# A change to a kernel

A Trainium2 kernel in raw Bass. Each change is traced through the code before it is run; then its result is given, and at the end why.

## The inputs

From the reference program:

~~~python
kernel_name = 'mk_adj_resnorm_d4_adj_r2_b1f5b5'
~~~

The reference program's inputs, by name, type and shape:

~~~text
x: float32 [128, 128, 128]
adj: float32 [128, 128, 128]
nodemask: float32 [128, 128]
L0_gnn_W: float32 [128, 128]
L0_gnn_bias: float32 [128]
L0_gnn_prelu_a: float32 []
L1_gnn_weight: float32 [128, 128]
L1_gnn_bias: float32 [128]
L2_gnn_weight: float32 [5, 128, 128]
L2_gnn_w_ih: float32 [384, 128]
L2_gnn_w_hh: float32 [384, 128]
L2_gnn_b_ih: float32 [384]
L2_gnn_b_hh: float32 [384]
L3_gnn_W1: float32 [5, 128, 256]
L3_gnn_b1: float32 [5, 256]
L3_gnn_W2: float32 [5, 256, 128]
L3_gnn_b2: float32 [5, 128]
L3_gnn_fusion_w: float32 [5]
~~~

## The kernel

This version passes the check below. Parts that the changes do not touch are left out, as marked.

~~~python
from contextlib import ExitStack
import concourse.bass as bass
from concourse import mybir
ALU = mybir.AluOpType
ACT = mybir.ActivationFunctionType
F32 = mybir.dt.float32
F32R = mybir.dt.float32r
F16 = mybir.dt.float16
AX_X = mybir.AxisListType.X
P = 128
EPS = 1e-5
RUNS = [[(0, 25)], [(0, 9)], [(0, 1), (9, 6)], [(6, 3), (12, 3)], [(3, 3), (9, 3)]]
SIZES = [sum(n for _, n in runs) for runs in RUNS]
OFFS = [sum(SIZES[:g]) for g in range(len(SIZES))]
SLOTS = sum(SIZES)
NODES = SIZES[0]
# ... lines 17 to 19 left out
def graph_stack_kernel(nc, x, adj, nodemask, w0, bias0, prelu_a, w1, bias1, gw, w_ih, w_hh,
                       b_ih, b_hh, l3_w1, l3_b1, l3_w2, l3_b2, fusion_w, out):
    B, N, D = x.shape
    L = gw.shape[0]
    G4 = 4
    STEPS_A = B // G4
    ITERS = B // (2 * G4)
    GC = 16
    STEPS_C = B // GC
# ... lines 29 to 34 stand in the diff
    GATE = 3 * D
    HC = l3_w1.shape[2] // P
    CS = GC * SLOTS
    SMALL = 6 + NG + NG * HC
    assert N == P and D == P
    an_dram = nc.dram_tensor("an_dram", (B, sum(SQ)), F32, kind="Internal").ap()
    adj_nm = adj.rearrange("s n m -> n s m")
    x_nm = x.rearrange("s n d -> n s d")
    out_nm = out.rearrange("s n d -> n s d")
    ctx = ExitStack()
    with ctx:
        def sem(name):
            return ctx.enter_context(nc.semaphore(name))
        def sb(name, shape, dt=F32, scope=ctx):
            return scope.enter_context(nc.sbuf_tensor(name, shape, dt))
        x2 = sb("x2", [P, B * D])
# ... lines 51 to 55 left out
        bih, bhh = smallT[:, 0:3], smallT[:, 3:6]
        b2T, b1T = smallT[:, 6:6 + NG], smallT[:, 6 + NG:SMALL]
        nbn = sb("nbn", [P, 1])
        brz = sb("brz", [P, 2])
        maskT = sb("maskT", [P, B])
        half = sb("half", [P, GC])
        eps = sb("eps", [P, GC])
        minus = sb("minus", [P, GC])
        wx_hi = sb("wx_hi", [P, L * GATE], F32R)
        wx_lo = sb("wx_lo", [P, L * GATE], F32R)
        wh_hi = sb("wh_hi", [P, GATE], F32R)
        wh_lo = sb("wh_lo", [P, GATE], F32R)
# ... lines 68 to 73 left out
        bank = [psum[:, i * 512:(i + 1) * 512] for i in range(8)]
# ... lines 75 to 82 left out
        adj25 = sb("adj25", [P, NODES * NODES], scope=sa)
        cmp_a = sb("cmp_a", [P, sum(SQ)], scope=sa)
        deg = sb("deg", [P, SLOTS], scope=sa)
# ... lines 86 to 111 left out
        m2 = sb("m2", [P, B // 2 * 2 * SLOTS])
        n2 = sb("n2", [P, B // 2 * 2 * SLOTS])
        X2S = [sb(f"x2s{s}", [P, G4 * D]) for s in range(2)]
# ... lines 115 to 117 left out
        YB = [sb(f"yb{s}", [P, G4 * D]) for s in range(2)]
        STB = [sb(f"stb{s}", [P, G4 * 6]) for s in range(2)]
        MVB = [sb(f"mvb{s}", [P, G4 * 2]) for s in range(2)]
        VEB = [sb(f"veb{s}", [P, G4]) for s in range(2)]
        RSB = [sb(f"rsb{s}", [P, G4]) for s in range(2)]
        sbb = ExitStack()
        A16 = [sb(f"a16_{s}", [P, G4 * N], F16, scope=sbb) for s in range(2)]
        HT = [sb(f"ht{s}", [P, G4 * N], scope=sbb) for s in range(2)]
        HT_HI = [sb(f"hth{s}", [P, G4 * N], F32R, scope=sbb) for s in range(2)]
        HT_LO = [sb(f"htl{s}", [P, G4 * N], F32R, scope=sbb) for s in range(2)]
        PT_HI = [sb(f"pth{s}", [P, G4 * N], F32R, scope=sbb) for s in range(2)]
        PT_LO = [sb(f"ptl{s}", [P, G4 * N], F32R, scope=sbb) for s in range(2)]
        HN_HI = [sb(f"hnh{s}", [P, G4 * D], F16, scope=sbb) for s in range(2)]
        HN_LO = [sb(f"hnl{s}", [P, G4 * D], F16, scope=sbb) for s in range(2)]
        RT = [sb(f"rt{s}", [P, G4 * N], scope=sbb) for s in range(2)]
        ZW = [sb(f"zw{s}", [P, G4 * N], scope=sbb) for s in range(2)]
        ZH = [sb(f"zh{s}", [P, G4 * N], scope=sbb) for s in range(2)]
# ... lines 135 to 141 left out
        YO = sb("yo", [P, 2 * GC * D])
# ... lines 143 to 171 left out
        n2_zero = sem("n2_zero")
# ... lines 173 to 186 left out
        b_ldx, b_lda, b_a16 = sem2("b_ldx"), sem2("b_lda"), sem2("b_a16")
        b_t0, b_h0 = sem2("b_t0"), sem2("b_h0")
        b_hnh, b_hnl, b_hth, b_htl = sem2("b_hnh"), sem2("b_hnl"), sem2("b_hth"), sem2("b_htl")
        b_at, b_ph, b_pl = sem2("b_at"), sem2("b_ph"), sem2("b_pl")
        b_R, b_I, b_Z = sem2("b_R"), sem2("b_I"), sem2("b_Z")
        b_r, b_t1, b_t2, b_z, b_n = sem2("b_r"), sem2("b_t1"), sem2("b_t2"), sem2("b_z"), sem2("b_n")
        b_zh, b_hn, b_q, b_h, b_tp = sem2("b_zh"), sem2("b_hn"), sem2("b_q"), sem2("b_h"), sem2("b_tp")
        b_ye, b_ym = sem2("b_ye"), sem2("b_ym")
        b_y, b_bs, b_mv, b_ve, b_rs, b_x3 = (sem2("b_y"), sem2("b_bs"), sem2("b_mv"), sem2("b_ve"),
                                             sem2("b_rs"), sem2("b_x3"))
# ... lines 197 to 209 left out
        c_out = [sem(f"c_out{i}") for i in range(2)]
# ... lines 211 to 218 left out
        def run_a(eng, role):
# ... lines 220 to 222 left out
            with eng.Fori(2, STEPS_A // 4) as j:
# ... lines 224 to 228 left out
        def run_b(eng, half_step):
            n = len(items)
            def item(i, it):
                at = it + i // n
                if isinstance(at, int) and not 0 <= at < ITERS:
# ... lines 234 to 240 stand in the diff
                    half(j, it)
            half(-1, 0)
            body(0)
# ... lines 244 to 250 stand in the diff
                step(k, lambda lag: 0 <= k - lag < STEPS_C)
        def wait_apart(eng, signal, value):
            eng.wait_ge(w_ident, 2)
            eng.wait_ge(signal, value)
        def slots(t, g):
            return t.rearrange("p (s c) -> p s c", c=SLOTS)[:, :, OFFS[g]:OFFS[g] + SIZES[g]]
        def slots2(lo, g):
            two = psum[:, lo * 512:(lo + 2) * 512].rearrange("p (b x) -> p b x", b=2)[:, :, 0:GC // 2 * SLOTS]
            return two.rearrange("p b (s c) -> p b s c", c=SLOTS)[:, :, :, OFFS[g]:OFFS[g] + SIZES[g]]
        def by_group(lo, g):
            second = 0 < g < NG - 1
            c = GC * (OFFS[g] - NODES) if second else GC * NODES if g else 0
            return bank[lo + second][:, c:c + GC * SIZES[g]]
        def grp(t, g):
            return t[:, GC * OFFS[g]:GC * (OFFS[g] + SIZES[g])]
        def per_graph(ap, g):
            return ap.rearrange("p (s n) -> p s n", n=SIZES[g])
        def cols(t, i):
            return t[:, i * P:(i + 1) * P]
# ... lines 270 to 272 left out
        def _(sp):
# ... lines 274 to 290 left out
            def load_a(k, m, has):
                if not has(0):
                    return
                if not (isinstance(k, int) and k < 4):
                    sp.wait_ge(a_xu, k - 3)
                sp.dma_start(v4(ADJ[m][:, :]), adj_nm[:, bass.ds(k * G4, G4), :]).then_inc(a_ld[m], 16)
                sp.dma_start(v4(X0[m][:, :]), x_nm[:, bass.ds(k * G4, G4), :]).then_inc(a_ld[m], 16)
            for k in range(4):
                load_a(k, k, lambda lag: True)
            sp.dma_start(adj25[:, :].rearrange("s (i j) -> s i j", i=NODES),
                         adj[:, 0:NODES, 0:NODES]).then_inc(w_ld_a25, 16)
# ... lines 302 to 306 left out
            with sp.Fori(1, STEPS_A // 4) as j:
                for m in range(4):
                    load_a(j * 4 + m, m, lambda lag: True)
            def load_b(s, it):
                if not (isinstance(it, int) and it == 0):
                    sp.wait_ge(b_t0[s], it)
                    sp.wait_ge(b_hnl[s], L * it - (L - 1))
                    sp.wait_ge(b_a16[s], it)
                q = it * 2 + s
                sp.dma_start(X2S[s][:, :], x2[:, bass.ds(q * G4 * D, G4 * D)]).then_inc(b_ldx[s], 16)
                sp.dma_start(v4(ADJR[s][:, :]), adj_nm[:, bass.ds(q * G4, G4), :]).then_inc(b_lda[s], 16)
            sp.wait_ge(w_v, W_AN)
            sp.dma_start(an_dram, anT[:, :]).then_inc(an_st, 16)
# ... lines 320 to 326 stand in the diff
            an = [an_dram[:, SQ_OFFS[g]:SQ_OFFS[g] + SQ[g]].rearrange("s (j i) -> j s i", i=SIZES[g])
                  for g in range(NG)]
            for g in range(NG):
                at = 0
                for m0, cnt in RUNS[g]:
                    for par in range(G4):
                        r, c = par * NODES + m0, par * SLOTS + OFFS[g]
                        sp.dma_start(m2v[r:r + cnt, :, c:c + SIZES[g]], an[g][at:at + cnt, par:B:G4, :])\
                          .then_inc(l3_ld, 16)
                    at += cnt
                for par in range(2):
# ... lines 338 to 344 stand in the diff
                for s in range(2):
                    sp.wait_ge(b_x3[s], (k + 1) * G4 * GC // (2 * G4))
                xv = x2[0:NODES, k * GC * D:(k + 1) * GC * D].rearrange("p (q t d) -> p q t d", t=G4, d=D)
                for t in range(G4):
                    sp.dma_start(X3Q[k % 4][t * NODES:(t + 1) * NODES, :].rearrange("p (q d) -> p q d", d=D),
                                 xv[:, :, t, :]).then_inc(c_ldx[k % 4], 16)
            for s in range(2):
                sp.wait_ge(b_t0[s], ITERS)
                sp.wait_ge(b_hnl[s], L * (ITERS - 1) + 1)
                load_c(s)
            for s in range(2):
                sp.wait_ge(b_a16[s], ITERS)
                load_c(2 + s)
            for k in range(STEPS_C + 2):
                if 4 <= k + 2 < STEPS_C:
                    sp.wait_ge(c_xq, k - 1)
                    load_c(k + 2)
                if k >= 2:
                    sp.wait_ge(c_yq, k - 1)
                    for t in range(G4):
                        sp.dma_start(out_nm[0:NODES, (k - 2) * GC + t:(k - 1) * GC:G4, :],
                                     XQ[k % 2][t * NODES:(t + 1) * NODES, :].rearrange("p (q d) -> p q d", d=D))\
                          .then_inc(c_outq[k % 2], 16)
                if 1 <= k <= STEPS_C:
                    sp.wait_ge(c_yoh, 2 * k)
                    sp.wait_ge(c_yop, k)
                    h = (k + 1) % 2
                    sp.dma_start(out_nm[NODES:N, (k - 1) * GC:k * GC, :],
# ... lines 373 to 379 stand in the diff
            nc.gpsimd.memset(ident[:, :], 0.0).then_inc(w_ident, 1)
            pool.wait_ge(w_ident, 1)
            nc.gpsimd.affine_select(out=ident[:, :], in_=ident[:, :], compare_op=ALU.not_equal, fill=1.0,
                                    base=0, pattern=[[-1, P]], channel_multiplier=1).then_inc(w_ident, 1)
            nc.gpsimd.memset(half[:, :], -0.5).then_inc(w_consts, 1)
# ... lines 385 to 393 left out
            def rstd(mv, ve, rs, n, s_mv, at, s_ve, s_rs):
                pool.wait_ge(s_mv, at)
                nc.gpsimd.tensor_tensor(ve[:, :], mv.rearrange("p (s t) -> p s t", t=2)[:, :, 1],
                                        eps[:, 0:n], ALU.add).then_inc(s_ve, 1)
                pool.wait_ge(s_ve, at)
                nc.gpsimd.tensor_tensor(rs, ve[:, :], half[:, 0:n], ALU.pow).then_inc(s_rs, 1)
            def step_a(k, m, has):
                p = m % 2
                if has(1):
# ... lines 403 to 405 left out
                    nc.gpsimd.tensor_tensor(WS0[(m - 1) % 2][:, :], UP[:, :], X0[(m - 1) % 4][:, :], ALU.add)\
                      .then_inc(a_xu, 1)
                if has(2):
                    rstd(MV0[p][:, :], VE0, RS0[p][:, :], G4, a_mv0, k - 1, a_ve0, a_rs0)
                if has(4):
                    rstd(MV1[p][:, :], VE1, RS1[p][:, :], G4, a_mv1, k - 3, a_ve1, a_rs1)
                    nc.gpsimd.tensor_tensor(NM1[p][:, :], MV1[p][:, 0:2 * G4:2], minus[:, 0:G4], ALU.mult)\
                      .then_inc(a_nmn, 1)
                    pool.wait_ge(a_rs1, k - 3)
                    pool.wait_ge(a_nmn, k - 3)
                    nc.gpsimd.tensor_tensor(NM1[p][:, :], NM1[p][:, :], RS1[p][:, :], ALU.mult)\
# ... lines 417 to 427 stand in the diff
                    pool.wait_ge(b_hth[s], n1)
                    if l == 0:
                        pool.wait_ge(b_h0[s], it + 1)
                    nc.gpsimd.tensor_tensor(HT_LO[s][:, :], HT[s][:, :], HT_HI[s][:, :].bitcast(F32),
                                            ALU.subtract).then_inc(b_htl[s], 1)
                if prev:
                    s, l, it = prev
                    n1 = it * L + l + 1
# ... lines 436 to 460 stand in the diff
                    nc.gpsimd.tensor_tensor(yo, x3, MVC[:, 2 * c0:2 * c1:2].unsqueeze(2).to_broadcast([P, ON_POOL, D]),
                                            ALU.subtract).then_inc(c_dev, 1)
                    pool.wait_ge(c_dev, k)
                    nc.gpsimd.tensor_tensor(yo, yo, RSC[:, c0:c1].unsqueeze(2).to_broadcast([P, ON_POOL, D]),
                                            ALU.mult).then_inc(c_yop, 1)
                if has(2):
                    pool.wait_ge(c_mvq, k - 1)
                    nc.gpsimd.tensor_tensor(VEQ[0:QN, :], MVQ[0:QN, 1:2 * QUADS:2], eps[0:QN, 0:QUADS], ALU.add)\
# ... lines 469 to 472 left out
                if has(0):
# ... lines 474 to 477 left out
                    rstd(MVC[:, h * GC * 2:(h + 1) * GC * 2], VEC, RSC[:, h * GC:(h + 1) * GC], GC,
# ... lines 479 to 481 left out
        def _(act):
            act.wait_ge(w_tr, 1)
            nc.scalar.activation(maskT[:, :], bank[5][:, 0:P], ACT.Copy).then_inc(w_ev, 1)
            nc.scalar.activation(wT[:, 0:3 * P], bank[6][:, 0:3 * P], ACT.Copy).then_inc(w_ev, 1)
            nc.scalar.activation(wT[:, 3 * P:7 * P], bank[4][:, :], ACT.Copy).then_inc(w_ev, 1)
            nc.scalar.activation(wT[:, 7 * P:8 * P], bank[5][:, P:2 * P], ACT.Copy).then_inc(w_ev, 1)
            nc.scalar.activation(smallT[:, :], bank[5][:, 2 * P:2 * P + SMALL], ACT.Copy).then_inc(w_ev, 1)
            nc.scalar.activation(wh_hi[:, :], bank[7][:, 0:3 * P], ACT.Copy).then_inc(w_hi, 1)
            for l in range(L):
                act.wait_ge(w_prod, l + 1)
                nc.scalar.activation(wx_hi[:, l * GATE:(l + 1) * GATE], bank[l][:, 0:GATE], ACT.Copy)\
                  .then_inc(w_hi, 1)
            act.wait_ge(w_v, W_FMX)
            nc.scalar.activation(fw[:, :], fw[:, :], ACT.Exp, bias=fmx[:, 0:1], accum_out=fsum[:, 0:1])\
              .then_inc(w_exp, 1)
            def step_a(k, m, has):
# ... lines 498 to 502 left out
                if has(0):
# ... lines 504 to 506 left out
                    nc.scalar.activation(ADJT[m][:, :], bank[0][:, :], ACT.Copy).then_inc(a_adjT, 1)
                if has(3):
                    act.wait_ge(a_y1, k - 2)
                    nc.scalar.activation(YT1[:, :], bank[3][:, :], ACT.Copy).then_inc(a_yT1, 1)
                if has(1):
                    if has(2):
                        act.wait_ge(a_w0, k - 1)
                    nc.scalar.activation(UN[:, :], bank[2][:, :], ACT.Relu, scale=-1.0).then_inc(a_un, 1)
                if has(0):
                    act.wait_ge(a_y0, k + 1)
                    nc.scalar.activation(YT0[:, :], bank[1][:, :], ACT.Copy).then_inc(a_yT0, 1)
                if has(5):
                    wait_apart(act, a_nm1, k - 4)
                    p = (m - 5) % 2
                    for i in range(G4):
                        last = nc.scalar.activation(x2[:, bass.ds(((k - 5) * G4 + i) * D, D)],
                                                    cols(WS1[p], i), ACT.Identity,
                                                    bias=NM1[p][:, i:i + 1], scale=RS1[p][:, i:i + 1])
# ... lines 525 to 549 stand in the diff
                    nc.scalar.activation(RT[s][:, :], bank[4 * s][:, :], ACT.Sigmoid,
                                         bias=brz[:, 0:1]).then_inc(b_r[s], 1)
# ... lines 552 to 573 stand in the diff
            def apply_c(k, some):
                h = k % 2
                for i in some:
                    c = h * GC + i
                    last = nc.scalar.activation(YO[:, c * D:(c + 1) * D],
                                                x2[:, (k * GC + i) * D:(k * GC + i + 1) * D],
                                                ACT.Identity, bias=NMC[:, c:c + 1], scale=RSC[:, c:c + 1])
                last.then_inc(c_yoh, 1)
            def step_c(k, has):
# ... lines 583 to 589 stand in the diff
                    nc.scalar.activation(SP_T[:, :].rearrange("p (b x) -> p b x", b=2),
                                         psum[:, 2 * 512:4 * 512].rearrange("p (b x) -> p b x", b=2)[:, :, 0:CS // 2],
                                         ACT.Copy).then_inc(c_st, 1)
                if has(1):
                    act.wait_ge(c_n, k)
                    nc.scalar.activation(TN[0:2 * SLOTS, :], psum[0:2 * SLOTS, 6 * 512:8 * 512], ACT.Copy)\
                      .then_inc(c_tn, 1)
                if has(0):
                    act.wait_ge(c_h[0], k + 1)
                    for g in range(NG):
                        last = nc.scalar.activation(grp(HID[0], g), by_group(0, g), ACT.Relu,
                                                    bias=b1T[:, g * HC:g * HC + 1])
                    last.then_inc(c_rh[0], 1)
                if has(1):
                    act.wait_ge(c_o, k)
                    ov = OT[:, :].rearrange("p (b s c) -> p b s c", b=2, c=NODES)
                    oa = OA[:, :].rearrange("p (b s c) -> p b s c", b=2, c=ADDED)
                    for g in range(NG):
                        c = OFFS[g] - NODES
                        nc.scalar.activation(oa[:, :, :, c:c + SIZES[g]] if g else ov, slots2(2, g), ACT.Relu,
                                             bias=nwb2[:, g:g + 1], scale=nw[:, g:g + 1]).then_inc(c_ro, 1)
                    apply_c(k - 1, range(ON_ACT // 2, ON_ACT))
                if has(0):
                    act.wait_ge(c_t, k + 1)
                    for g in TT_ON_ACT:
                        last = nc.scalar.activation(slots(TT[:, :], g), per_graph(by_group(4, g), g), ACT.Copy)
                    last.then_inc(c_tt, 1)
            for s in range(2):
                act.wait_ge(b_tp[s], ITERS * L)
            run_c(step_c)
        @block.vector
        def _(dve):
            def norm(tile, st, mv, n, s_in, at, s_bs, s_mv):
                wait_apart(dve, s_in, at)
                for i in range(n):
                    last = nc.vector.bn_stats(st[:, 6 * i:6 * i + 6], tile[:, i * D:(i + 1) * D])
                last.then_inc(s_bs, 1)
                wait_apart(dve, s_bs, at)
                for i in range(n):
                    last = nc.vector.bn_aggr(mv[:, 2 * i:2 * i + 2], st[:, 6 * i:6 * i + 6])
                last.then_inc(s_mv, 1)
            def apply(dst, tile, mv, rs, n, s_rs, at, s_out):
                dve.wait_ge(s_rs, at)
                for i in range(n):
                    last = nc.vector.tensor_scalar(dst(i), tile[:, i * D:(i + 1) * D], mv[:, 2 * i:2 * i + 1],
                                                   rs[:, i:i + 1], ALU.subtract, ALU.mult)
                last.then_inc(s_out, 1)
            dve.wait_ge(w_hi, 1)
            nc.vector.tensor_tensor(wh_lo[:, :], bank[7][:, 0:3 * P], wh_hi[:, :].bitcast(F32),
                                    ALU.subtract).then_inc(w_lo, 1)
            for l in range(L):
                dve.wait_ge(w_hi, l + 2)
                sl = slice(l * GATE, (l + 1) * GATE)
                nc.vector.tensor_tensor(wx_lo[:, sl], bank[l][:, 0:GATE], wx_hi[:, sl].bitcast(F32),
                                        ALU.subtract).then_inc(w_lo, 1)
            dve.wait_ge(w_ld_bias, 16 * 5)
            dve.wait_ge(w_zero, 3)
            nc.vector.tensor_scalar(nalpha[:, :], alpha[:, :], -1.0, None, ALU.mult).then_inc(w_bias, 1)
# ... lines 648 to 652 left out
            for i in range(2):
                nc.vector.tensor_tensor(v4(bias_kn[i][32:33, :]),
                                        bias_in[i][32:33, :].unsqueeze(1).to_broadcast([1, G4, D]),
                                        bias_hi[i][32:33, :].bitcast(F32).unsqueeze(1).to_broadcast([1, G4, D]),
                                        ALU.subtract).then_inc(w_bias, 1)
# ... lines 658 to 684 left out
            for g in range(NG):
                last = nc.vector.tensor_reduce(deg[:, OFFS[g]:OFFS[g] + SIZES[g]], ca[g], AX_X, ALU.add)
            link(last)
            link(nc.vector.tensor_scalar(deg0[:, :], deg[:, :], 0.0, None, ALU.is_equal))
            link(nc.vector.tensor_tensor(deg[:, :], deg[:, :], deg0[:, :], ALU.add))
            link(nc.vector.tensor_scalar(deg0[:, :], deg0[:, :], -1.0, 1.0, ALU.mult, ALU.add))
            dve.wait_ge(w_pow, 1)
            link(nc.vector.tensor_tensor(dinv[:, :], dinv[:, :], deg0[:, :], ALU.mult))
            an = [anT[:, SQ_OFFS[g]:SQ_OFFS[g] + SQ[g]].rearrange("s (j i) -> s j i", i=SIZES[g])
                  for g in range(NG)]
            for g in range(NG):
                d = dinv[:, OFFS[g]:OFFS[g] + SIZES[g]]
                last = nc.vector.tensor_tensor(an[g], ca[g].rearrange("s i j -> s j i"),
                                               d.unsqueeze(1).to_broadcast([P, SIZES[g], SIZES[g]]), ALU.mult)
            link(last)
            for g in range(NG):
                d = dinv[:, OFFS[g]:OFFS[g] + SIZES[g]]
                last = nc.vector.tensor_tensor(an[g], an[g],
                                               d.unsqueeze(2).to_broadcast([P, SIZES[g], SIZES[g]]), ALU.mult)
# ... lines 704 to 706 left out
            link(nc.vector.tensor_scalar(nw[:, :], fw[:, :], fsum[:, 0:1], None, ALU.mult))
            link(nc.vector.tensor_tensor(nwb2[:, :], nw[:, :], b2T[:, :], ALU.mult))
            assert count[0] == W_ALL
            def step_a(k, m, has):
                if has(1):
                    dve.wait_ge(a_un, k)
                    dve.wait_ge(a_xu, k)
                    nc.vector.scalar_tensor_tensor(WS0[(m - 1) % 2][:, :], UN[:, :], nalpha[:, 0:1],
                                                   WS0[(m - 1) % 2][:, :], ALU.mult, ALU.add).then_inc(a_w0, 1)
                if has(2):
                    p = m % 2
                    apply(lambda i: cols(X1[(m - 2) % 4], i), WS0[p], MV0[p], RS0[p], G4, a_rs0, k - 1, a_x1)
                if has(3):
# ... lines 720 to 723 left out
                    nc.vector.tensor_tensor(WS1[p][:, :], bank[4][:, :], X1[(m - 3) % 4][:, :], ALU.add)\
                      .then_inc(a_w1, 1)
                if has(1):
                    p = (m - 1) % 2
                    norm(WS0[p], ST0, MV0[p], G4, a_w0, k, a_bs0, a_mv0)
                if has(3):
# ... lines 730 to 738 stand in the diff
                    nc.vector.tensor_scalar(A16[s][:, :], ADJR[s][:, :], 0.0, None, ALU.not_equal)\
                      .then_inc(b_a16[s], 1)
# ... lines 741 to 769 stand in the diff
                    dve.wait_ge(b_ph[s], n1)
                    nc.vector.tensor_tensor(PT_LO[s][:, :], bank[4 * s + 3][:, :],
                                            PT_HI[s][:, :].bitcast(F32), ALU.subtract).then_inc(b_pl[s], 1)
# ... lines 773 to 799 stand in the diff
                    h = (k + 1) % 2
                    wait_apart(dve, c_rs, k)
                    nc.vector.scalar_tensor_tensor(NMC[:, h * GC:(h + 1) * GC],
                                                   MVC[:, h * GC * 2:(h + 1) * GC * 2:2], -1.0,
                                                   RSC[:, h * GC:(h + 1) * GC], ALU.mult, ALU.mult)\
                      .then_inc(c_nm, 1)
                if has(2):
# ... lines 807 to 810 left out
                    nc.vector.tensor_tensor(xq[0:QN, :], bank[0][0:QN, :], X3Q[(k - 2) % 4][0:QN, :], ALU.add)\
                      .then_inc(c_xq, 1)
                    wait_apart(dve, c_xq, k - 1)
                    for i in range(QUADS):
                        last = nc.vector.bn_stats(STQ[0:QN, 6 * i:6 * i + 6], xq[0:QN, i * D:(i + 1) * D])
                    last.then_inc(c_bsq, 1)
                    wait_apart(dve, c_bsq, k - 1)
                    for i in range(QUADS):
                        last = nc.vector.bn_aggr(MVQ[0:QN, 2 * i:2 * i + 2], STQ[0:QN, 6 * i:6 * i + 6])
                    last.then_inc(c_mvq, 1)
                if has(0):
                    for s in range(2):
                        dve.wait_ge(b_x3[s], (k + 1) * G4 * GC // (2 * G4))
                    for i in range(GC):
                        last = nc.vector.bn_stats(STC[:, 6 * i:6 * i + 6], x2[:, (k * GC + i) * D:(k * GC + i + 1) * D])
# ... lines 826 to 830 left out
                    for i in range(GC):
                        c = k % 2 * GC + i
                        last = nc.vector.bn_aggr(MVC[:, 2 * c:2 * c + 2], STC[:, 6 * i:6 * i + 6])
                    last.then_inc(c_mv, 1)
                if has(2):
                    xq = XQ[k % 2]
                    wait_apart(dve, c_rsq, k - 1)
                    for i in range(QUADS):
                        last = nc.vector.tensor_scalar(xq[0:QN, i * D:(i + 1) * D], xq[0:QN, i * D:(i + 1) * D],
                                                       MVQ[0:QN, 2 * i:2 * i + 1], RSQ[0:QN, i:i + 1],
                                                       ALU.subtract, ALU.mult)
                    last.then_inc(c_yq, 1)
                if has(0):
                    dve.wait_ge(c_h[1], k + 1)
                    for g in range(NG):
                        last = nc.vector.tensor_scalar(grp(HID[1], g), by_group(6, g),
                                                       b1T[:, g * HC + 1:g * HC + 2], 0.0, ALU.add, ALU.max)
                    last.then_inc(c_rh[1], 1)
                if has(1):
# ... lines 850 to 852 left out
                    for done, (n0, cnt, at) in enumerate(ADDS):
                        if done == ADDS_FREE:
                            dve.wait_ge(c_add, (k - 1) * len(ADDS) + done)
                        nc.vector.tensor_tensor(ov[:, :, n0:n0 + cnt], ov[:, :, n0:n0 + cnt],
                                                oa[:, :, at:at + cnt], ALU.add).then_inc(c_add, 1)
# ... lines 858 to 864 left out
        def _(pe):
# ... lines 866 to 890 left out
            def step_a(k, m, has):
# ... lines 892 to 903 left out
                if has(3):
                    mp = (m - 3) % 4
                    pe.wait_ge(a_x1, k - 2)
                    four(bank[3], lambda i: cols(X1[mp], i), lambda i: cols(ADJT[mp], i), a_y1)
                if has(0):
                    pe.wait_ge(a_adjT, k + 1)
                    four(bank[1], lambda i: cols(X0[m], i), lambda i: cols(ADJT[m], i), a_y0)
                if has(3):
# ... lines 912 to 914 left out
                    four(bank[4], lambda i: cols(YT1, i), lambda i: w1_sb[:, :], a_z1, bias_kn[1])
            run_a(pe, step_a)
            W2 = 2 * SLOTS
            def support(k):
                pe.wait_ge(c_ldx[k % 4], 16 * G4 * (k // 4 + 1))
                w4 = G4 * SLOTS
                for q in range(QUADS):
                    c = q % 2 * w4
                    last = mm(bank[2 + q // 2][:, c:c + w4], X3Q[k % 4][0:QN, q * D:(q + 1) * D],
                              m2[0:QN, (k * QUADS + q) * w4:(k * QUADS + q + 1) * w4], start=True, stop=True)
                last.then_inc(c_s, 1)
            def hi_passes(dst, w_h, w_l, col, h, start):
                mm(dst[:, :], w_h[:, col:col + P], h[:, :], start=start, stop=False)
                mm(dst[:, :], w_l[:, col:col + P], h[:, :], start=False, stop=False)
            def lo_pass(dst, w_h, col, lo, stop):
                return mm(dst[:, :], w_h[:, col:col + P], lo[:, :], start=False, stop=stop)
            def start(s, it):
                pe.wait_ge(b_ldx[s], 16 * it + 16)
                if not (isinstance(it, int) and it == 0):
                    pe.wait_ge(b_h[s], it * L)
                for i in range(G4):
                    last = nc.tensor.transpose(cols(bank[4 * s + 2], i), cols(X2S[s], i), ident[:, :])
                last.then_inc(b_t0[s], 1)
            def half_b(cur, prev, nxt, tails):
                if cur:
                    s, l, it = cur
                    n0 = it * L + l
                    n1 = n0 + 1
                    first = isinstance(n0, int) and n0 == 0
                    g = l * GATE
                    b_r0, b_z1, b_n2, b_m3 = bank[4 * s:4 * s + 4]
                    pe.wait_ge(b_hth[s], n1)
                    if not first:
                        pe.wait_ge(b_z[s], n0)
                    hi_passes(b_z1, wh_hi, wh_lo, P, HT_HI[s], True)
                    if l == 0:
                        pe.wait_ge(b_a16[s], it + 1)
                    if not first:
                        pe.wait_ge(b_t2[s], n0)
                    pe.wait_ge(b_hnh[s], n1)
# ... lines 955 to 980 stand in the diff
                    s, l, it = prev
                    if not cur:
                        pe.wait_ge(l3_ld, 16 * L3_LOADS)
                        pe.wait_ge(b_h[0], ITERS * L)
                        pe.wait_ge(b_t2[0], ITERS * L)
                        support(0)
                    pe.wait_ge(b_h[s], it * L + l + 1)
                    for i in range(G4):
                        last = nc.tensor.transpose(cols(bank[4 * s], i), cols(HT[s], i), ident[:, :])
# ... lines 990 to 997 stand in the diff
            def step_c(k, has):
                if has(2):
                    pe.wait_ge(c_add, (k - 1) * len(ADDS))
                    for q in range(QUADS):
# ... lines 1002 to 1015 left out
                def hid(c, lo):
                    for g in range(NG):
                        last = mm(by_group(lo, g), v1[:, (g * HC + c) * P:(g * HC + c + 1) * P],
                                  slots(SP_T[:, :], g), start=True, stop=True)
                    last.then_inc(c_h[c], 1)
                if has(0):
                    pe.wait_ge(c_st, k + 1)
                    if k == 0:
                        pe.wait_ge(b_ye[0], ITERS)
                        pe.wait_ge(b_z[0], ITERS * L)
# ... lines 1026 to 1028 left out
                if has(1):
                    pe.wait_ge(c_tn, k)
                    for i in range(PAIRS):
                        c = i % (PAIRS // 2) * W2
                        last = mm(bank[2 + i // (PAIRS // 2)][:, c:c + W2], TN[0:W2, i * P:(i + 1) * P],
                                  n2[0:W2, ((k - 1) * PAIRS + i) * W2:((k - 1) * PAIRS + i + 1) * W2],
                                  start=True, stop=True)
                    last.then_inc(c_o, 1)
                if has(0):
                    if k == 0:
                        pe.wait_ge(b_h[1], ITERS * L)
                        pe.wait_ge(b_t2[1], ITERS * L)
                    hid(1, 6)
                    if k == 0:
                        pe.wait_ge(b_ye[1], ITERS)
                        pe.wait_ge(b_z[1], ITERS * L)
# ... lines 1045 to 1048 left out
                                      grp(HID[c], g), start=c == 0 and g < 2, stop=c == HC - 1 and g >= NG - 2,
                                      skip_group_check=True)
                    last.then_inc(c_t, 1)
            run_c(step_c)
W_BRZ, W_FMX, W_DEG, W_AN, W_ALL = 2, 4, 9, 13, 16
# ... lines 1054 to 1059 stand in the diff
        'L3_gnn_W2', 'L3_gnn_b2', 'L3_gnn_fusion_w']
def kernel(**inputs):
    import numpy as _np
    import concourse.bacc as _bacc
    from concourse import mybir as _mybir
# ... lines 1065 to 1078 left out
~~~

## The check

Each version is built for the chip and then run in the instruction-level simulator with its race detector on. The run must end, and the outputs must be finite and agree with the reference within bounds. A version can fail by a data race, a semaphore race, a deadlock, NaN or inf, wrong values, a read of memory that it has not written, or a refusal by the build. The simulator fills memory that was never written with NaN and refuses most reads of bytes that still belong to an earlier tile.

## Change 1, to the kernel above

~~~diff
--- before.py
+++ after.py
@@ -29,6 +29,7 @@
     PAIRS = GC // 2
     QUADS = GC // G4
     QN = G4 * NODES
+    ROWS_LO = 32
     ADDED = SLOTS - NODES
     ON_POOL = 8
     ON_ACT = GC - ON_POOL
@@ -234,7 +235,7 @@
                     return None
                 return (*items[i % n], at)
             def half(j, it):
-                tails = [t if t and t[1] == L - 1 else None for t in (item(j - d, it) for d in (2, 3, 4, 5))]
+                tails = [t if t and t[1] == L - 1 else None for t in (item(j - d, it) for d in range(9))]
                 half_step(item(j, it), item(j - 1, it), item(j + 1, it), tails)
             def body(it):
                 for j in range(n):
@@ -244,7 +245,7 @@
             with eng.Fori(1, ITERS - 1) as it:
                 body(it)
             body(ITERS - 1)
-            for j in range(5):
+            for j in range(8):
                 half(n + j, ITERS - 1)
         def run_c(step):
             for k in range(STEPS_C + 2):
@@ -320,7 +321,9 @@
             sp.wait_ge(a_x2, STEPS_A)
             for s in range(2):
                 load_b(s, 0)
-            sp.wait_ge(n2_zero, 4)
+            for s in range(2):
+                load_b(s, 1)
+            sp.wait_ge(n2_zero, 2 * ZERO_PARTS)
             sp.wait_ge(an_st, 16)
             n2v = n2[:, :].rearrange("p (q c) -> p q c", c=2 * SLOTS)
             m2v = m2[:, :].rearrange("p (q c) -> p q c", c=G4 * SLOTS)
@@ -338,7 +341,7 @@
                     r = par * SLOTS + OFFS[g]
                     sp.dma_start(n2v[r:r + SIZES[g], :, r:r + SIZES[g]], an[g][:, par:B:2, :])\
                       .then_inc(l3_ld, 16)
-            with sp.Fori(1, ITERS) as it:
+            with sp.Fori(2, ITERS) as it:
                 for s in range(2):
                     load_b(s, it)
             def load_c(k):
@@ -373,7 +376,7 @@
                                  YO[NODES:N, h * GC * D:(h + 1) * GC * D].rearrange("p (s d) -> p s d", s=GC))\
                       .then_inc(c_out[h], 16)
             for i in range(2):
-                sp.wait_ge(c_out[i], 16 * (STEPS_C // 2))
+                sp.wait_ge(c_out[i], 32 * (STEPS_C // 2))
                 sp.wait_ge(c_outq[i], 16 * G4 * (STEPS_C // 2))
         @block.gpsimd
         def _(pool):
@@ -417,11 +420,14 @@
                       .then_inc(a_nm1, 1)
             run_a(pool, step_a)
             pool.wait_ge(a_x2, STEPS_A)
-            for h in range(2):
-                w = B // 2 * SLOTS
-                nc.gpsimd.memset(n2[:, h * w:(h + 1) * w], 0.0).then_inc(n2_zero, 1)
-                nc.gpsimd.memset(m2[:, h * w:(h + 1) * w], 0.0).then_inc(n2_zero, 1)
+            def zero_part(part):
+                w = B * SLOTS // ZERO_PARTS
+                nc.gpsimd.memset(n2[:, part * w:(part + 1) * w], 0.0).then_inc(n2_zero, 1)
+                nc.gpsimd.memset(m2[:, part * w:(part + 1) * w], 0.0).then_inc(n2_zero, 1)
             def half_b(cur, prev, nxt, tails):
+                if tails[6]:
+                    s, l, it = tails[6]
+                    rstd(MVB[s][:, :], VEB[s], RSB[s][:, :], G4, b_mv[s], it + 1, b_ve[s], b_rs[s])
                 if cur:
                     s, l, it = cur
                     n1 = it * L + l + 1
@@ -436,25 +442,27 @@
                     pool.wait_ge(b_z[s], n1)
                     nc.gpsimd.tensor_tensor(ZH[s][:, :], ZW[s][:, :], HT[s][:, :], ALU.mult)\
                       .then_inc(b_zh[s], 1)
-                if tails[0]:
-                    s, l, it = tails[0]
+                    if isinstance(it, int) and it == 0 and 2 * l + s < ZERO_PARTS:
+                        zero_part(2 * l + s)
+                if tails[3]:
+                    s, l, it = tails[3]
+                    q = it * 2 + s
+                    wait_apart(pool, b_ym[s], it + 1)
+                    nc.gpsimd.tensor_tensor(YB[s][:, :], YB[s][:, :], x2[:, bass.ds(q * G4 * D, G4 * D)],
+                                            ALU.add).then_inc(b_y[s], 1)
+                if tails[2]:
+                    s, l, it = tails[2]
                     q = it * 2 + s
                     wait_apart(pool, b_ye[s], it + 1)
                     nc.gpsimd.tensor_tensor(v4(YB[s][:, :]), v4(YB[s][:, :]),
                                             maskT[:, bass.ds(q * G4, G4)].unsqueeze(2).to_broadcast([P, G4, D]),
                                             ALU.mult).then_inc(b_ym[s], 1)
-                    wait_apart(pool, b_ym[s], it + 1)
-                    nc.gpsimd.tensor_tensor(YB[s][:, :], YB[s][:, :], x2[:, bass.ds(q * G4 * D, G4 * D)],
-                                            ALU.add).then_inc(b_y[s], 1)
-                if tails[2]:
-                    s, l, it = tails[2]
-                    rstd(MVB[s][:, :], VEB[s], RSB[s][:, :], G4, b_mv[s], it + 1, b_ve[s], b_rs[s])
             run_b(pool, half_b)
             def step_c(k, has):
                 if has(1):
                     wait_apart(pool, c_rs, k)
                     if k >= 3:
-                        pool.wait_ge(c_out[(k + 1) % 2], 16 * ((k - 1) // 2))
+                        pool.wait_ge(c_out[(k + 1) % 2], 32 * ((k - 1) // 2))
                     c0, c1 = (k + 1) % 2 * GC + ON_ACT, (k + 1) % 2 * GC + GC
                     yo = YO[:, c0 * D:c1 * D].rearrange("p (s d) -> p s d", d=D)
                     x3 = x2[:, ((k - 1) * GC + ON_ACT) * D:k * GC * D].rearrange("p (s d) -> p s d", d=D)
@@ -525,25 +533,25 @@
                     last.then_inc(a_x2, 1)
             run_a(act, step_a)
             def half_b(cur, prev, nxt, tails):
-                if tails[0]:
-                    s, l, it = tails[0]
-                    act.wait_ge(b_tp[s], it * L + L)
-                    nc.scalar.activation(YB[s][:, :], bank[4 * s][:, :], ACT.Copy).then_inc(b_ye[s], 1)
                 if prev:
                     s, l, it = prev
                     act.wait_ge(b_Z[s], it * L + l + 1)
                     nc.scalar.activation(ZW[s][:, :], bank[4 * s + 1][:, :], ACT.Sigmoid,
                                          bias=brz[:, 1:2]).then_inc(b_z[s], 1)
+                    act.wait_ge(b_t2[s], it * L + l + 1)
+                    nc.scalar.activation(bank[4 * s + 2][:, :], RT[s][:, :], ACT.Tanh, bias=nbn[:, 0:1], scale=-1.0)\
+                      .then_inc(b_n[s], 1)
                 if cur:
                     s, l, it = cur
                     act.wait_ge(b_at[s], it * L + l + 1)
                     nc.scalar.activation(PT_HI[s][:, :], bank[4 * s + 3][:, :], ACT.Copy)\
                       .then_inc(b_ph[s], 1)
-                if prev:
-                    s, l, it = prev
-                    act.wait_ge(b_t2[s], it * L + l + 1)
-                    nc.scalar.activation(bank[4 * s + 2][:, :], RT[s][:, :], ACT.Tanh, bias=nbn[:, 0:1], scale=-1.0)\
-                      .then_inc(b_n[s], 1)
+                if nxt and nxt[1] == 0:
+                    s, l, it = nxt
+                    act.wait_ge(b_ldx[s], 16 * it + 16)
+                    if not (isinstance(it, int) and it == 0):
+                        act.wait_ge(b_at[s], it * L)
+                    nc.scalar.activation(HN_HI[s][:, :], X2S[s][:, :], ACT.Copy).then_inc(b_hnh[s], 1)
                 if cur:
                     s, l, it = cur
                     act.wait_ge(b_R[s], it * L + l + 1)
@@ -552,22 +560,24 @@
                 if nxt:
                     s, l, it = nxt
                     if l == 0:
-                        act.wait_ge(b_ldx[s], 16 * it + 16)
-                        if not (isinstance(it, int) and it == 0):
-                            act.wait_ge(b_at[s], it * L)
-                        nc.scalar.activation(HN_HI[s][:, :], X2S[s][:, :], ACT.Copy).then_inc(b_hnh[s], 1)
                         act.wait_ge(b_t0[s], it + 1)
                         nc.scalar.activation(HT_HI[s][:, :], bank[4 * s + 2][:, :], ACT.Copy)\
                           .then_inc(b_hth[s], 1)
-                        if not (isinstance(it, int) and it == 0):
-                            act.wait_ge(b_tp[s], it * L)
-                        nc.scalar.activation(HT[s][:, :], bank[4 * s + 2][:, :], ACT.Copy).then_inc(b_h0[s], 1)
                     else:
                         act.wait_ge(b_h[s], it * L + l)
                         nc.scalar.activation(HT_HI[s][:, :], HT[s][:, :], ACT.Copy).then_inc(b_hth[s], 1)
                         act.wait_ge(b_tp[s], it * L + l)
                         nc.scalar.activation(HN_HI[s][:, :], bank[4 * s][:, :], ACT.Copy)\
                           .then_inc(b_hnh[s], 1)
+                if tails[1]:
+                    s, l, it = tails[1]
+                    act.wait_ge(b_tp[s], it * L + L)
+                    nc.scalar.activation(YB[s][:, :], bank[4 * s][:, :], ACT.Copy).then_inc(b_ye[s], 1)
+                if nxt and nxt[1] == 0:
+                    s, l, it = nxt
+                    if not (isinstance(it, int) and it == 0):
+                        act.wait_ge(b_tp[s], it * L)
+                    nc.scalar.activation(HT[s][:, :], bank[4 * s + 2][:, :], ACT.Copy).then_inc(b_h0[s], 1)
             act.wait_ge(w_v, W_BRZ)
             act.wait_ge(a_x2, STEPS_A)
             run_b(act, half_b)
@@ -583,7 +593,7 @@
                 if has(1):
                     wait_apart(act, c_nm, k)
                     if k >= 3:
-                        act.wait_ge(c_out[(k + 1) % 2], 16 * ((k - 1) // 2))
+                        act.wait_ge(c_out[(k + 1) % 2], 32 * ((k - 1) // 2))
                     apply_c(k - 1, range(ON_ACT // 2))
                 if has(0):
                     act.wait_ge(c_s, k + 1)
@@ -730,9 +740,34 @@
                     p = (m - 3) % 2
                     norm(WS1[p], ST1, MV1[p], G4, a_w1, k - 2, a_bs1, a_mv1)
             run_a(dve, step_a)
+            def apply_b(tail, graphs):
+                s, l, it = tail
+                wait_apart(dve, b_rs[s], it + 1)
+                for i in graphs:
+                    nc.vector.tensor_scalar(x2[:, bass.ds(((it * 2 + s) * G4 + i) * D, D)], cols(YB[s], i),
+                                            MVB[s][:, 2 * i:2 * i + 1], RSB[s][:, i:i + 1],
+                                            ALU.subtract, ALU.mult).then_inc(b_x3[s], 1)
             def half_b(cur, prev, nxt, tails):
-                if nxt and nxt[1] == 0:
-                    s, l, it = nxt
+                if cur and cur[1] == 0:
+                    s, l, it = cur
+                    dve.wait_ge(b_hnh[s], it * L + 1)
+                    nc.vector.tensor_tensor(HN_LO[s][:, :], X2S[s][:, :], HN_HI[s][:, :], ALU.subtract)\
+                      .then_inc(b_hnl[s], 1)
+                if tails[5]:
+                    s, l, it = tails[5]
+                    wait_apart(dve, b_y[s], it + 1)
+                    for i in range(G4):
+                        last = nc.vector.bn_stats(STB[s][:, 6 * i:6 * i + 6], cols(YB[s], i))
+                    last.then_inc(b_bs[s], 1)
+                if prev:
+                    s, l, it = prev
+                    n1 = it * L + l + 1
+                    dve.wait_ge(b_r[s], n1)
+                    dve.wait_ge(b_hn[s], n1)
+                    nc.vector.scalar_tensor_tensor(RT[s][:, :], bank[4 * s + 2][:, :], bhh[:, 2:3],
+                                                   RT[s][:, :], ALU.add, ALU.mult).then_inc(b_t1[s], 1)
+                if cur and cur[1] == 0:
+                    s, l, it = cur
                     dve.wait_ge(b_lda[s], 16 * it + 16)
                     if not (isinstance(it, int) and it == 0):
                         dve.wait_ge(b_at[s], it * L)
@@ -741,29 +776,30 @@
                 if prev:
                     s, l, it = prev
                     n1 = it * L + l + 1
-                    dve.wait_ge(b_r[s], n1)
-                    dve.wait_ge(b_hn[s], n1)
-                    nc.vector.scalar_tensor_tensor(RT[s][:, :], bank[4 * s + 2][:, :], bhh[:, 2:3],
-                                                   RT[s][:, :], ALU.add, ALU.mult).then_inc(b_t1[s], 1)
-                if cur:
-                    s, l, it = cur
-                    n1 = it * L + l + 1
-                    dve.wait_ge(b_hnh[s], n1)
-                    nc.vector.tensor_tensor(HN_LO[s][:, :], X2S[s][:, :] if l == 0 else bank[4 * s][:, :],
-                                            HN_HI[s][:, :], ALU.subtract).then_inc(b_hnl[s], 1)
-                if prev:
-                    s, l, it = prev
-                    n1 = it * L + l + 1
                     dve.wait_ge(b_t1[s], n1)
                     dve.wait_ge(b_I[s], n1)
                     nc.vector.tensor_tensor(RT[s][:, :], bank[4 * s + 3][:, :], RT[s][:, :], ALU.add)\
                       .then_inc(b_t2[s], 1)
-                if tails[1]:
-                    s, l, it = tails[1]
-                    wait_apart(dve, b_y[s], it + 1)
+                if cur and cur[1] > 0:
+                    s, l, it = cur
+                    n1 = it * L + l + 1
+                    dve.wait_ge(b_hnh[s], n1)
+                    nc.vector.tensor_tensor(HN_LO[s][:, :], bank[4 * s][:, :], HN_HI[s][:, :], ALU.subtract)\
+                      .then_inc(b_hnl[s], 1)
+                if tails[5]:
+                    s, l, it = tails[5]
+                    wait_apart(dve, b_bs[s], it + 1)
                     for i in range(G4):
-                        last = nc.vector.bn_stats(STB[s][:, 6 * i:6 * i + 6], cols(YB[s], i))
-                    last.then_inc(b_bs[s], 1)
+                        last = nc.vector.bn_aggr(MVB[s][:, 2 * i:2 * i + 2], STB[s][:, 6 * i:6 * i + 6])
+                    last.then_inc(b_mv[s], 1)
+                if prev:
+                    s, l, it = prev
+                    n1 = it * L + l + 1
+                    n = bank[4 * s + 2][:, :]
+                    dve.wait_ge(b_z[s], n1)
+                    dve.wait_ge(b_n[s], n1)
+                    nc.vector.scalar_tensor_tensor(n, ZW[s][:, :], 1.0, n, ALU.subtract, ALU.mult)\
+                      .then_inc(b_q[s], 1)
                 if cur:
                     s, l, it = cur
                     n1 = it * L + l + 1
@@ -773,27 +809,14 @@
                 if prev:
                     s, l, it = prev
                     n1 = it * L + l + 1
-                    n = bank[4 * s + 2][:, :]
-                    dve.wait_ge(b_z[s], n1)
-                    dve.wait_ge(b_n[s], n1)
-                    nc.vector.scalar_tensor_tensor(n, ZW[s][:, :], 1.0, n, ALU.subtract, ALU.mult)\
-                      .then_inc(b_q[s], 1)
                     dve.wait_ge(b_zh[s], n1)
                     dve.wait_ge(b_q[s], n1)
-                    nc.vector.tensor_tensor(HT[s][:, :], n, ZH[s][:, :], ALU.add).then_inc(b_h[s], 1)
-                if tails[3]:
-                    s, l, it = tails[3]
-                    wait_apart(dve, b_rs[s], it + 1)
-                    for i in range(G4):
-                        nc.vector.tensor_scalar(x2[:, bass.ds(((it * 2 + s) * G4 + i) * D, D)], cols(YB[s], i),
-                                                MVB[s][:, 2 * i:2 * i + 1], RSB[s][:, i:i + 1],
-                                                ALU.subtract, ALU.mult).then_inc(b_x3[s], 1)
-                if tails[1]:
-                    s, l, it = tails[1]
-                    wait_apart(dve, b_bs[s], it + 1)
-                    for i in range(G4):
-                        last = nc.vector.bn_aggr(MVB[s][:, 2 * i:2 * i + 2], STB[s][:, 6 * i:6 * i + 6])
-                    last.then_inc(b_mv[s], 1)
+                    nc.vector.tensor_tensor(HT[s][:, :], bank[4 * s + 2][:, :], ZH[s][:, :], ALU.add)\
+                      .then_inc(b_h[s], 1)
+                if tails[6]:
+                    apply_b(tails[6], range(G4 // 2))
+                if tails[8]:
+                    apply_b(tails[8], range(G4 // 2, G4))
             run_b(dve, half_b)
             def step_c(k, has):
                 if has(1):
@@ -955,26 +978,26 @@
                     for i in range(G4):
                         mm(cols(b_m3, i), cols(HN_HI[s], i), cols(A16[s], i), start=i == 0, stop=False,
                            skip_group_check=True)
+                    if l == 0:
+                        pe.wait_ge(b_h0[s], it + 1)
+                    hi_passes(b_n2, wh_hi, wh_lo, 2 * P, HT_HI[s], True)
                     pe.wait_ge(b_hnl[s], n1)
                     for i in range(G4):
                         last = mm(cols(b_m3, i), cols(HN_LO[s], i), cols(A16[s], i), start=False, stop=i == G4 - 1,
                                   skip_group_check=True)
                     last.then_inc(b_at[s], 1)
-                    if l == 0:
-                        pe.wait_ge(b_h0[s], it + 1)
-                    hi_passes(b_n2, wh_hi, wh_lo, 2 * P, HT_HI[s], True)
                     if l == 0 and not first:
                         pe.wait_ge(b_ye[s], it)
                     hi_passes(b_r0, wh_hi, wh_lo, 0, HT_HI[s], True)
+                    pe.wait_ge(b_htl[s], n1)
+                    lo_pass(b_n2, wh_hi, 2 * P, HT_LO[s], True).then_inc(b_hn[s], 1)
+                    lo_pass(b_r0, wh_hi, 0, HT_LO[s], False)
                     pe.wait_ge(b_ph[s], n1)
                     hi_passes(b_r0, wx_hi, wx_lo, g, PT_HI[s], False)
-                    pe.wait_ge(b_htl[s], n1)
-                    lo_pass(b_r0, wh_hi, 0, HT_LO[s], False)
+                    lo_pass(b_z1, wh_hi, P, HT_LO[s], False)
                     pe.wait_ge(b_pl[s], n1)
                     lo_pass(b_r0, wx_hi, g, PT_LO[s], True).then_inc(b_R[s], 1)
-                    lo_pass(b_z1, wh_hi, P, HT_LO[s], False)
                     hi_passes(b_m3, wx_hi, wx_lo, g + 2 * P, PT_HI[s], True)
-                    lo_pass(b_n2, wh_hi, 2 * P, HT_LO[s], True).then_inc(b_hn[s], 1)
                 if nxt and nxt[1] == 0:
                     start(nxt[0], nxt[2])
                 if prev:
@@ -990,8 +1013,8 @@
                     last.then_inc(b_tp[s], 1)
                 if cur:
                     s, l, it = cur
+                    lo_pass(b_m3, wx_hi, g + 2 * P, PT_LO[s], True).then_inc(b_I[s], 1)
                     hi_passes(b_z1, wx_hi, wx_lo, g + P, PT_HI[s], False)
-                    lo_pass(b_m3, wx_hi, g + 2 * P, PT_LO[s], True).then_inc(b_I[s], 1)
                     lo_pass(b_z1, wx_hi, g + P, PT_LO[s], True).then_inc(b_Z[s], 1)
             pe.wait_ge(a_x2, STEPS_A)
             run_b(pe, half_b)
@@ -1054,6 +1077,7 @@
 ADDS = [(0, 9, 0), (9, 6, 10), (0, 1, 9), (6, 3, 16), (12, 3, 19), (3, 3, 22), (9, 3, 25)]
 ADDS_FREE = 2
 TT_ON_ACT, TT_ON_DVE = (0, 4), (1, 2, 3)
+ZERO_PARTS = 8
 L3_LOADS = 4 * sum(len(r) for r in RUNS) + 2 * NG
 _INS = ['x', 'adj', 'nodemask', 'L0_gnn_W', 'L0_gnn_bias', 'L0_gnn_prelu_a', 'L1_gnn_weight', 'L1_gnn_bias',
         'L2_gnn_weight', 'L2_gnn_w_ih', 'L2_gnn_w_hh', 'L2_gnn_b_ih', 'L2_gnn_b_hh', 'L3_gnn_W1', 'L3_gnn_b1',
~~~

### Trace

1. Hunks in order.
- New constant `ROWS_LO = 32`.
- `tails` becomes `range(9)`, so `tails[d]` is the item d halves back. The drain grows from 5 to 8 halves.
- SP: `load_b(s, 1)` is issued early, the `n2_zero` target becomes `2 * ZERO_PARTS`, and the Fori starts at 2.
- SP end: the `c_out` wait becomes `32 * (STEPS_C // 2)`.
- Pool: the zeroing of n2/m2 moves into half_b as parts, and tails move to 6/3/2. The step_c wait on `c_out` becomes 32 per trip.
- ACT: ZW, Tanh, PT_HI, HN_HI, YB and the HT copy are reordered. The step_c wait on `c_out` becomes 32 per trip.
- DVE: HN_LO, A16, stats, q and HT are reordered, and apply is split over halves 6 and 8.
- PE: passes on banks 4s..4s+3 are reordered.
- `ZERO_PARTS = 8`.

2. Tails. For a last-layer item at index i, `tails[d]` fires at half i+d. The largest index used is 8, and the drain reaches half n+7, which is item n-1 at d=8. No tail is lost.

3. Do all 16 zeroing increments occur? `zero_part(2 * l + s)` sits under `prev`, guarded by `isinstance(it, int) and it == 0`. It therefore fires in `body(0)` for items that become prev at j <= n-1. The last item of iteration 0 becomes prev only inside the Fori, where `it` is not an int. That item would matter only if part 7 belonged to it, which would mean L = 4. wT has 8 blocks, and evacuation fills 3+4+1 of them. Three blocks of w_ih plus one per gw layer would give L = 5, so l = 3, s = 1 is not last. This is read off the evacuated blocks, so here it stays an inference. If it holds, part 7 falls inside `body(0)` and `n2_zero` reaches 16.

4. Does the SP cycle with phase B? `load_b(s, 1)` waits for `b_t0[s] >= 1`, `b_hnl[s] >= 1` and `b_a16[s] >= 1`. All three come from iteration 0, whose inputs `load_b(s, 0)` loaded earlier. Parts are zeroed during iteration 0, which needs no l3 load; the printed `l3_ld` wait stands only under `not cur`. Loads for `it` = 2 follow the l3 DMAs, so iteration 2 may start late but is not blocked by a cycle. The memset of each part precedes the DMAs into n2/m2 through the full count of 16.

5. PE order, l = 0. `hi_passes(b_n2, ...)` overwrites bank 4s+2, which ACT reads for HT_HI and HT. `pe.wait_ge(b_h0[s], it + 1)` now stands directly before it, and the HT copy is ACT's last read of that bank. For l > 0, `b_hth` follows `b_h`, which follows DVE's read of n. `hi_passes(b_m3, ..., True)` restarts bank 4s+3 after `b_pl`; PT_LO waits for `b_ph`, so both readers are finished.

6. Do the readers of b_hn, b_I and b_Z still get complete sums? `lo_pass(b_n2, ...)` closes n2 after `b_htl`. r0 takes hi h, lo h, hi p, lo p before `b_R`. z1 takes the HT_LO pass, then the three PT passes before `b_Z`. The m3 stop pass carries `b_I`. Every term is still present, and each bank's start pass comes first.

7. Do ACT, DVE and PE block one another within a half? ACT's Tanh of prev waits for `b_t2`. DVE reaches t2 after HN_LO or A16 of cur (loads and an earlier `b_hnh`), t1 (`b_r`, `b_hn` of the preceding half) and `b_I`. Then DVE does HN_LO for l > 0, PE issues `b_at`, and ACT does PT_HI. DVE's q needs z and n, both issued by ACT before PT_HI. DVE's h needs `b_zh`; Pool first needs `b_hth`, and `b_h0` for l = 0, both issued one half earlier. ACT's YB copy waits for `b_tp` of prev, which follows that h. No cycle appears in these lines.

8. YB reuse. ACT writes YB at d=1, and the previous user's last apply is at d=8 of an item 2L halves earlier. The new YB write waits for `b_tp`, behind `b_h` from a DVE instruction queued after that apply. The Trainium skill gives the VectorE queue as strict FIFO, and the h instruction's semaphore fires after it. For L = 5 the distance is 3 halves.

9. rstd, bn and apply. bn_stats and bn_aggr at d=5 are separated by `wait_apart(dve, b_bs[s], it + 1)`. Pool's rstd at d=6 waits for `b_mv`, and apply waits for `b_rs`. Pool's mask multiply at d=2 signals `b_ym`, which the add at d=3 waits for. `b_x3` still rises by 4 per tail, so the step C targets hold.

10. `c_out`: which increments meet the doubled targets? The store in SP is `sp.dma_start(out_nm[NODES:N, ...], YO[NODES:N, ...])` with `.then_inc(c_out[h], 16)`, and it stands in the diff's context unchanged. It runs once per k for 1 <= k <= STEPS_C, with `h = (k + 1) % 2`. k=1 raises c_out[0] to 16, k=2 raises c_out[1] to 16, and k=3 would raise c_out[0] to 32. `ROWS_LO` appears nowhere in the changed lines, so no second store per step is added.

11. Trip k=3 of step_c. Pool executes `pool.wait_ge(c_out[(k + 1) % 2], 32 * ((k - 1) // 2))`, which is c_out[0] >= 32. Only the k=1 store has happened, so the value is 16. The second increment comes from SP at k=3, behind `sp.wait_ge(c_yop, 3)`. The third `c_yop` comes from the Pool instruction after this very wait. ACT has the same wait before `apply_c(k - 1, range(ON_ACT // 2))`, and SP also needs `c_yoh` >= 6. Pool and ACT wait for SP, and SP waits for both.

12. Could a left-out line raise c_out? The earlier version's final wait was `16 * (STEPS_C // 2)`, which exactly equals the printed store's total for the semaphore. adj25 is indexed by graph on partitions and maskT is `[P, B]`. B = 128 would give STEPS_C = 8, and k=3 occurs. Even with fewer steps, SP's last wait asks for 32 per store while 16 per store arrive, so it cannot end.

13. Weighing. Phase B's reorderings close on the printed waits; the riskiest is YB reuse, held by `b_tp` behind `b_h`. If L were 4, step 3 would also be a missing increment and likewise a hang. The `c_out` targets are certain on every schedule: the forecast is a deadlock in phase C at k=3, Pool and ACT against SP.

Verdict before the run: it deadlocks (chance of passing: 2 in 100).

### Result

The version deadlocked.

~~~text
DeadlockException: Deadlock detected!
simulate(): machine quiescent with 33 timeline(s) still parked — deadlock:
  core 0 I-1855: parked on SemWait { wait: SyncWait { sync_type: semaphore, id: 249, ant_name: Some("c_out0"), wait_mode: sem_ge_imm, wait_value: Some(32), wait_reg: None }, receive_overhead_ns: 8 }
  core 0 I-302: parked on SemWait { wait: SyncWait { sync_type: semaphore, id: 248, ant_name: Some("c_yq"), wait_mode: sem_ge_imm, wait_value: Some(2), wait_reg: None }, receive_overhead_ns: 0 }
  core 0 I-3502: parked on SemWait { wait: SyncWait { sync_type: semaphore, id: 247, ant_name: Some("c_rsq"), wait_mode: sem_ge_imm, wait_value: Some(2), wait_reg: None }, receive_overhead_ns: 7 }
[cut]
~~~

## Trying a fix

Steps 10 and 11 found it: I-1855 wants c_out0 at 32, and one store gives 16. SP parks earlier than step 11 says, on c_yq at 2, behind DVE's c_rsq. The repair supplies the second store, split at the unused `ROWS_LO`; lowering targets would drop that split.

~~~diff
--- before.py
+++ after.py
@@ -373,7 +373,8 @@
                     sp.wait_ge(c_yop, k)
                     h = (k + 1) % 2
-                    sp.dma_start(out_nm[NODES:N, (k - 1) * GC:k * GC, :],
-                                 YO[NODES:N, h * GC * D:(h + 1) * GC * D].rearrange("p (s d) -> p s d", s=GC))\
-                      .then_inc(c_out[h], 16)
+                    for r0, r1 in ((NODES, ROWS_LO), (ROWS_LO, N)):
+                        sp.dma_start(out_nm[r0:r1, (k - 1) * GC:k * GC, :],
+                                     YO[r0:r1, h * GC * D:(h + 1) * GC * D].rearrange("p (s d) -> p s d", s=GC))\
+                          .then_inc(c_out[h], 16)
             for i in range(2):
                 sp.wait_ge(c_out[i], 32 * (STEPS_C // 2))
~~~

Rows 25 to 31 and 32 to 127 cover the old range once, and each step now adds 32, matching the three doubled waits. The next increments of the same semaphore follow those waits through `c_yop` and `c_yoh`, so the shared count should raise no semaphore race. What remains is a fault that the deadlock hid in later steps or in the values of phase B; the trace found none, so passing is likely. Chance of passing: 91 in 100.

The patched version passed the check.

The run confirms that two stores of 16 per step meet the doubled waits, and the values agree; the patched version was not run on a chip. The patch cures the fault and gives up no printed part of the change. No other hunk was tested alone, so none is proven singly.

## Why change 1 failed

By the code, a wait for at least a count passes only when that whole count has been added, so a target above the sum of the increments that can come before it is never met, and a target below that sum does not wait for all of those stores. Before the change one store met targets of 16, and the waits of Pool and ACT protected the reuse of `YO`. A chip would hang too, since no other printed line increments `c_out`; not run there.

The trace in hindsight. The verdict before the run was right, and steps 10 and 11 decided it.

One phrase in step 10 is false as written: "`ROWS_LO` appears nowhere in the changed lines". It appears once, in its definition `ROWS_LO = 32`; it has no use in the diff, so the conclusion stands.

Step 11 names `c_yop` and `c_yoh` as SP's obstacles. Both waits are real, but SP stopped before them.

Step 3 infers L = 5, and step 8's distance of 3 halves rests on it; no left-out line is needed for it: `L = gw.shape[0]` is printed, and `L2_gnn_weight` has the shape [5, 128, 128]. Step 3's "only if" is too narrow: any L below 5, not just 4, leaves a part unzeroed when `body(0)` ends. Step 12's B = 128 needs no left-out line: ACT copies `bank[5][:, 0:P]` into all of `maskT`, which is `[P, B]`, so B equals P.

The failing run reached step C, so the zeroing doubt in steps 3 and 13 produced no earlier hang; the patched version keeps those lines and passed.

To carry over. When a change alters the value that a semaphore is waited for, or the increments to it, add up the amounts of the `then_inc` calls that can run before the wait. A new constant with no use, such as `ROWS_LO` here, can mean that the lines that should use it are missing.
